# A change to a kernel

A Trainium2 kernel in raw Bass. Each change is traced through the code before it is run; then its result is given, and at the end why.

## The kernel

This version passes the check below. Parts that the changes do not touch are left out, as marked.

~~~python
import math
from contextlib import ExitStack, contextmanager
import numpy as np
import concourse.bass as bass
from concourse import mybir
F32 = mybir.dt.float32
F32R = mybir.dt.float32r
U8 = mybir.dt.uint8
U32 = mybir.dt.uint32
I32 = mybir.dt.int32
ALU = mybir.AluOpType
ACT = mybir.ActivationFunctionType
# ... lines 13 to 45 left out
        def sem(name):
            made.append(ctx.enter_context(nc.semaphore(f"{prefix}_{name}")))
            return made[-1]
# ... lines 49 to 54 left out
def conditioning(nc, t, g):
    with semaphores(nc, "c") as sem, ExitStack() as ctx:
# ... lines 57 to 97 left out
        def _(pe):
            def columns(bank, j, w, col, x):
                for k in range(KD):
                    last = nc.tensor.matmul(bank[:, j * B:(j + 1) * B], w[:, k, col * P:(col + 1) * P],
                                            x[:, k, :], start=(k == 0), stop=(k == KD - 1))
                return last
            def row(bank, w, c0, n, x):
                for k in range(KD):
                    last = nc.tensor.matmul(bank[0:B, 0:n], x[:, k, :], w[:, k, c0:c0 + n],
# ... lines 107 to 127 left out
            for n, bank in enumerate((ps[1], ps[2], ps[3])):
                last = row(bank, ada2, 512 * n, 512, h1)
# ... lines 130 to 193 left out
def split_weights(nc, engines, stage, sems, pieces, centre=None):
# ... lines 195 to 204 left out
    def scalar_share():
        for n, (src, hi, lo, c) in enumerate(pieces):
# ... lines 207 to 210 left out
            nc.scalar.activation(flat(hi), stage[:, n % 2, 0:w], ACT.Copy).then_inc(hi_done, 1)
    def vector_share():
        seen = 0
        for n, (src, hi, lo, c) in enumerate(pieces):
# ... lines 215 to 227 left out
            if lo is None:
                dve.sem_inc(lo_done, 1)
# ... lines 230 to 232 left out
class Attention:
    def __init__(self, name, heads, d, scale, gated, norm, eps):
# ... lines 235 to 240 left out
        self.vw = heads * self.vd
        self.oc = heads * self.vd // P
        self.vpiece = min(512, self.vw)
        self.vpieces = TT * self.vw // self.vpiece
# ... lines 245 to 250 left out
        turns = [("qk", c) for c in range(self.chunks)] + [("v", n) for n in range(self.vpieces)]
# ... lines 252 to 256 left out
                turns.append(("ln", 0))
            if self.qknorm and step + 2 < self.units:
                turns.append(("norm", step + 2))
        if len(turns) % 2:
            turns.append(("spare", 0))
        self.turns = turns
def o_row(a, u, h):
    return 64 * h if a.d == 64 else 64 * (u % 2) + 32 * h
def o_rows(a, u):
    return slice(64 * (u % 2), 64 * (u % 2) + 64) if a.vd == 32 else slice(0, P)
class Residual:
    def __init__(self, nc, dve, nm, n, s, bufs, g, eps):
        self.nc, self.dve, self.nm, self.n, self.s, self.bufs, self.g, self.eps = nc, dve, nm, n, s, bufs, g, eps
    def take(self, i, outs, gate, ready):
        nc, dve, s, (y, y2, stats, mv, ve, rstd, y_bias) = self.nc, self.dve, self.s, self.bufs
        dve.wait_ge(*ready)
        if self.nm[:2] in ("L0", "L2"):
            for t0, k, view in outs:
                if self.nm[:2] == "L2":
                    other = y_bias[:].unsqueeze(1).to_broadcast([P, k, D])
                else:
                    other = gate(t0, k)
                ins = nc.vector.tensor_tensor(y[:, t0:t0 + k, :], view, other, ALU.add if self.nm[:2] == "L2" else ALU.mult)
                ins.then_inc(s["taken"], 1)
            dve.wait_ge(s["taken"], len(outs) * (i + 1))
            return
        dve.wait_ge(s["xh"], i + 1) if self.nm[:2] == "L1" else None
        for t0, k, view in outs:
            tile = self.g["x"][:, bass.ds(i * self.n + t0, k), :]
            nc.vector.tensor_tensor(tile, view, tile, ALU.add).then_inc(s["taken"], 1)
        dve.wait_ge(s["taken"], len(outs) * (i + 1))
    def moments(self, i):
        nc, dve, s, n, (y, y2, stats, mv, ve, rstd, y_bias) = self.nc, self.dve, self.s, self.n, self.bufs
        if self.nm[:2] != "L2":
            return
        for j in range(n):
            nc.vector.bn_stats(stats[:, j, :], y[:, j, :]).then_inc(s["step"], 1)
        dve.wait_ge(s["step"], (2 * n + 2) * i + n)
        dve.sem_inc(s["passed"], 1)
        for j in range(n):
            nc.vector.bn_aggr(mv[:, j, :], stats[:, j, :]).then_inc(s["step"], 1)
        dve.wait_ge(s["step"], (2 * n + 2) * i + 2 * n)
        nc.vector.tensor_scalar(ve[:, 0:n], mv[:, 0:n, 1], self.eps, None, ALU.add).then_inc(s["ve2"], 1)
    def add(self, i, gate):
        nc, dve, s, n, (y, y2, stats, mv, ve, rstd, y_bias) = self.nc, self.dve, self.s, self.n, self.bufs
        if self.nm[:2] in ("L1", "L3"):
            return
        if self.nm[:2] == "L2":
            dve.wait_ge(s["rstd2"], i + 1)
            for j in range(n):
                ins = nc.vector.tensor_scalar(y2[:, j, :], y[:, j, :], mv[:, j, 0:1], rstd[:, j:j + 1],
                                              ALU.subtract, ALU.mult)
            ins.then_inc(s["step"], 1)
            dve.wait_ge(s["step"], (2 * n + 2) * i + 2 * n + 1)
            shaped = lambda v: v.rearrange("p (b t) d -> p b t d", t=TT)
            nc.vector.tensor_tensor(shaped(y[:, 0:n, :]), shaped(y2[:, 0:n, :]), gate, ALU.mult).then_inc(s["step"], 1)
            dve.wait_ge(s["step"], (2 * n + 2) * i + 2 * n + 2)
        dve.wait_ge(s["xh"], i + 1)
        tiles = self.g["x"][:, bass.ds(i * n, n), :]
        nc.vector.tensor_tensor(tiles, y[:, 0:n, :], tiles, ALU.add).then_inc(s["done"], 1)
def attention(nc, t, g, a):
    qknorm, masked = a.qknorm, a.name == "L2a"
    nm, C, U, HN, OC = a.name, a.chunks, a.units, a.hn, a.oc
    NR = len(a.turns)
    AT = {turn: n for n, turn in enumerate(a.turns)}
    bank_of = lambda *turn: ring[AT[turn] % 2]
    NB = 3
    KR = 4 if qknorm else C
    COPY = a.turns[1] if C == 8 else a.turns[0]
    FOLD, HIGH, LOW = a.turns[3:6] if C == 8 else a.turns[1:4]
# ... lines 327 to 332 stand in the diff
        sb = lambda n, s, d=F32: ctx.enter_context(nc.sbuf_tensor(f"{nm}_{n}", s, d))
        pb = lambda n: ctx.enter_context(nc.psum_tensor(f"{nm}_{n}", [P, 512], F32))
        ring = [pb("ring0"), pb("ring1")]
        s_ps = [pb("s0"), pb("s1")]
        st_ps = [pb("st0"), pb("st1")]
        o_ps, sum_ps = pb("o"), pb("sum")
        QW = a.heads * a.d
        wq = [sb(f"wq{j}", [P, KD, QW], F32R) for j in range(2)]
        wk = [sb(f"wk{j}", [P, KD, QW], F32R) for j in range(2)]
        wv = [sb(f"wv{j}", [P, KD, a.vw], F32R) for j in range(2)]
        wo = [sb(f"wo{j}", [P, OC, D], F32R) for j in range(2)]
        means = sb("means", [P, 16])
        xt = [sb(f"xt{j}", [P, KD, N], F32R) for j in range(2)]
        stats = sb("stats", [P, TT, 6])
        mv = sb("mv", [P, TT, 2])
        ve = sb("ve", [P, TT])
        rstd = sb("rstd", [P, TT])
        q32 = None if qknorm else sb("q32", [P, C, N])
        k_hi = sb("k_hi", [P, KR, N], F32R)
        k_lo = sb("k_lo", [P, KR, N], F32R)
        v = sb("v", [P, TT, a.vw])
        q_hi = sb("q_hi", [P, NB, 512], F32R)
        q_lo = sb("q_lo", [P, NB, 512], F32R)
        mx = sb("mx", [P, 4])
        shift = sb("shift", [P, 2, 512], F32R)
        prob = sb("prob", [P, 2, TT, 512])
        stage = prob[:].rearrange("p s t n -> p s (t n)")
        sums = sb("sums", [P, N])
        rsum = sb("rsum", [a.heads, N])
        rsum_hi, rsum_lo = sb("rsum_hi", [P, N], F32R), sb("rsum_lo", [P, N], F32R)
        spread = sb("spread", [P, OC * P], F32R)
        o_raw = sb("o_raw", [P, OC, N])
        o32 = sb("o32", [P, 2, 2 * N])
        y, y2 = (o32[:, j, :].rearrange("p (t d) -> p t d", d=D) for j in range(2))
        xm, xn = o32[:, 0, :].rearrange("p (k n) -> p k n", n=N), y2
        o_hi = sb("o_hi", [P, OC, N], F32R)
        o_lo = sb("o_lo", [P, OC, N], F32R)
        gate = y_bias = None
        if not qknorm:
            gate = sb("gate", [P, 2, D])
        if masked:
            y_bias = sb("y_bias", [P, D])
        if qknorm:
            raw = sb("raw", [P, C, 512])
            sq = sb("sq", [P, 512])
            rq_hi, rq_lo = sb("rq_hi", [P, 512], F32R), sb("rq_lo", [P, 512], F32R)
            qn = sb("qn", [P, 512])
            lnv, rstdq = qn[0:a.heads, :], sq[0:a.heads, :]
            eps_col = sb("eps_col", [P, 1])
        rstd2, ve2 = sb("rstd2", [P, TT]), sb("ve2", [P, TT])
        if masked:
            mask_u8 = sb("mask_u8", [P, TT, B], U8)
            kbias = sb("kbias", [P, TT])
            key_bias = sb("key_bias", [P, TT, B])
            mrow_u8 = sb("mrow_u8", [P, 2, B, N], U8)
            mrow = sb("mrow", [P, 512], F32R)
        landed = [sem("landed0"), sem("landed1")]
        hi_done, lo_done, centred = sem("hi_done"), sem("lo_done"), sem("centred")
        pre, consts = sem("pre"), sem("consts")
        stats_done, aggr_done, ve_done, rstd_done, xn_done = (sem(x) for x in ("stats", "aggr", "ve", "rstd", "xn"))
        xm_done, xhi_done, xlo_done = sem("xm"), sem("xhi"), sem("xlo")
        pe_first = sem("pe_first")
        turn_done, turn_free = sem("turn_done"), sem("turn_free")
        q32_done, khi_done = sem("q32"), sem("khi")
        qhi_done, qlo_done = sem("qhi"), sem("qlo")
        s_done, mx_done, shift_done = sem("s_done"), sem("mx"), sem("shift")
        st_done, p_done, pv_done = sem("st"), sem("p"), sem("pv")
# ... lines 400 to 406 stand in the diff
        rqhi_done, rqlo_done, qn_done, kn_done = (sem(x) for x in ("rqhi", "rqlo", "qn", "kn"))
        ve2_done, rstd2_done, passed_dve = sem("ve2"), sem("rstd2"), sem("passed_dve")
        mask_in, mrow_done, kb_done = sem("mask_in"), sem("mrow"), sem("kb")
        q_of = lambda c: raw[:, c, 0:N] if qknorm else q32[:, c, :]
        pieces = []
        part = lambda w, k, c0, c1: w[k * P:(k + 1) * P, c0:c1]
        for w_dram, dst, width in ((t[nm + "_wq"], wq, QW), (t[nm + "_wk"], wk, QW), (t[nm + "_wv"], wv, a.vw)):
            for k in range(KD):
                centred_piece = qknorm and dst is not wv
                pieces.append((w_dram[k * P:(k + 1) * P, :], dst[0][:, k, :], dst[1][:, k, :], centred_piece))
        for c in range(0, OC, 4):
            n = min(4, OC)
            pieces.append((t[nm + "_wo"][c * P:(c + n) * P, :].rearrange("(c p) n -> p c n", p=P),
                           wo[0][:, c:c + n, :], wo[1][:, c:c + n, :], False))
        pieces.append((t["spread_" + nm], spread[:], None, False))
        NP_ = len(pieces)
        block = ctx.enter_context(nc.Block())
        loader = lambda sp=None, act=None, dve=None: split_weights(
            nc, (sp, act, dve), stage, (landed, hi_done, lo_done), pieces, (means, centred))
        @block.sync
        def _(sp):
            if masked:
                sp.dma_start(mask_u8[:], t["mask_t"].bitcast(U8).rearrange("(k p) b -> p k b", p=P)).then_inc(mask_in, 16)
                for h in range(2):
                    sp.dma_start(mrow_u8[0:1, h, :, :], t["mask"].bitcast(U8).partition_broadcast(1)).then_inc(mask_in, 16)
            loader(sp=sp)[0]()
            if a.gated:
                at = GATE_AT[nm]
                for j in range(2):
                    sp.dma_start(gate[:, j, :], t["gate_rows"][at + j, 0, :].partition_broadcast(P)).then_inc(gate_in, 16)
            elif nm == "L1a":
                sp.dma_start(gate[:, 0, :], t["L1_cond_proj_b"].partition_broadcast(P)).then_inc(gate_in, 16)
            if nm == "L2a":
                sp.dma_start(y_bias[:], t["L2_cond_proj_b"].partition_broadcast(P)).then_inc(gate_in, 16)
            if a.gated:
                extra = 16 if nm == "L2a" else 0
                with sp.Fori(0, B - 1) as i:
                    sp.wait_ge(ep_done, i + 1)
                    for j in range(2):
                        sp.dma_start(gate[:, j, :], t["gate_rows"][at + j, bass.ds(i + 1, 1), :].squeeze(0).partition_broadcast(P)).then_inc(gate_in, 16)
        @block.gpsimd
        def _(pool):
            def gated_wait(s, val):
                pool.wait_ge(s, val)
                pool.sem_inc(passed, 1)
            for rows in [rsum_hi, rsum_lo] + ([rq_hi, rq_lo] if qknorm else []) + ([mrow] if masked else []):
                nc.gpsimd.memset(rows[:].bitcast(F32), 0.0).then_inc(pre, 1)
            def token_rstd(i):
                gated_wait(ve_done, i + 1)
                nc.gpsimd.tensor_tensor(rstd[:], ve[:], g["mhalf"][:, 0:TT], ALU.pow).then_inc(rstd_done, 1)
            if a.norm:
                token_rstd(0)
            def tail(j):
                if a.gated or nm == "L1a":
                    gated_wait(gate_in, (32 * j + 32 + (16 if nm == "L2a" else 0)) if a.gated else 16)
                    gated_wait(xn_done, j + 1)
                    tiles, row = g["x"][:, bass.ds(j * TT, TT), :], gate[:, 1 if a.gated else 0, :]
                    nc.gpsimd.tensor_tensor(tiles, tiles, row.unsqueeze(1).to_broadcast([P, TT, D]), ALU.add).then_inc(xh_done, 1)
                if nm == "L2a":
                    gated_wait(ve2_done, j + 1)
                    nc.gpsimd.tensor_tensor(rstd2[:], ve2[:], g["mhalf"][:, 0:TT], ALU.pow).then_inc(rstd2_done, 1)
            def next_tokens(i):
                if a.norm:
                    token_rstd(i + 1)
            def gains(i):
                col = lambda n: cols[:, COL_AT[n]:COL_AT[n] + 1]
                for c in range(C):
                    gated_wait(qn_done, i * C + c + 1)
                    nc.gpsimd.tensor_scalar(raw[:, c, N:2 * N], qn[:, N:2 * N], col("kn_g2"), col("kn_b2"), ALU.mult, ALU.add)\
                        .then_inc(kn_done, 1)
                    nc.gpsimd.tensor_scalar(q_of(c), qn[:, 0:N], col("qn_g2"), col("qn_b2"), ALU.mult, ALU.add)\
                        .then_inc(q32_done, 1)
                    if c == a.ln_step - 2 and not final_batch(i):
                        next_tokens(i)
            final_batch = lambda i: isinstance(i, int) and i == B - 1
            if qknorm:
                gains(0)
                with pool.Fori(1, B - 1) as i:
                    gains(i)
                gains(B - 1)
            else:
                next_tokens(0)
                with pool.Fori(1, B - 1) as i:
                    if a.one:
                        next_tokens(i)
                    tail(i - 1)
                    if not a.one:
                        next_tokens(i)
                tail(B - 2)
                tail(B - 1)
        @block.scalar
        def _(act):
            def tail_rows(j):
                act.wait_ge(rsum_done, j + 1)
                nc.scalar.activation(rsum_hi[0:a.heads, :], rsum[:], ACT.Copy).then_inc(rsum_hi_done, 1)
            def x_hi(i):
                act.wait_ge(xm_done, i + 1)
                nc.scalar.activation(xt[0][:], xm[:], ACT.Copy).then_inc(xhi_done, 1)
            def over(j, n):
                act.wait_ge(on_done, j * a.pieces + n + 1)
                if a.one:
                    for c in range(2):
                        vb = COL_AT["L1_cond_v_b"] + c
                        ins = nc.scalar.activation(o_hi[:, c, :], o32[:, 0, c * N:(c + 1) * N], ACT.Identity, bias=cols[:, vb:vb + 1])
                else:
                    ins = nc.scalar.activation(o_hi[:, 2 * n:2 * n + 2, :].rearrange("p c n -> p (c n)"), o32[:, n % 2, :], ACT.Copy)
                ins.then_inc(ohi_done, 1)
            def body(i, first, final):
                for kind, c in a.turns:
                    if not first and (kind, c) == HIGH:
                        tail_rows(i - 1)
# ... lines 518 to 523 stand in the diff
                    act.wait_ge(turn_done, i * NR + AT["qk", c] + 1)
                    if qknorm:
                        nc.scalar.activation(raw[:, c, :], bank[:], ACT.Copy).then_inc(raw_done, 1)
                        if c >= 1:
                            act.wait_ge(var_done, i * C + c)
                        nc.scalar.activation(sq[:], bank[:], ACT.Square).then_inc(sq_done, 1)
                    elif nm == "L1a":
                        qb, kb = COL_AT["L1_cond_q_b"] + c, COL_AT["L1_cond_k_b"] + c
                        nc.scalar.activation(q32[:, c, :], bank[:, 0:N], ACT.Identity, bias=cols[:, qb:qb + 1]).then_inc(q32_done, 1)
                        nc.scalar.activation(k_hi[:, c, :], bank[:, N:2 * N], ACT.Identity, bias=cols[:, kb:kb + 1]).then_inc(khi_done, 1)
                    else:
                        nc.scalar.activation(q32[:, c, :], bank[:, 0:N], ACT.Copy).then_inc(q32_done, 1)
                        nc.scalar.activation(k_hi[:, c, :], bank[:, N:2 * N], ACT.Copy).then_inc(khi_done, 1)
                if qknorm:
                    act.wait_ge(var_done, i * C + C)
                    nc.scalar.activation(lnv[:], st_ps[0][0:a.heads, :], ACT.Ln, bias=eps_col[0:a.heads, 0:1], scale=1.0 / a.d).then_inc(ln_done, 1)
                    act.wait_ge(ln_done, i + 1)
                    nc.scalar.activation(rstdq[:], lnv[:], ACT.Exp, scale=-0.5).then_inc(rq_done, 1)
                    act.wait_ge(rq_done, i + 1)
                    nc.scalar.activation(rq_hi[0:a.heads, :], rstdq[:], ACT.Copy).then_inc(rqhi_done, 1)
                def k_high(c):
                    act.wait_ge(kn_done, i * C + c + 1)
                    nc.scalar.activation(k_hi[:, c % KR, :], raw[:, c, N:2 * N], ACT.Copy).then_inc(khi_done, 1)
                def mask_q(u):
                    if a.one:
                        act.wait_ge(q32_done, i * C + C)
                        nc.scalar.activation(q_hi[:, 0, :], q32[:].rearrange("p c n -> p (c n)"), ACT.Copy).then_inc(qhi_done, 1)
                        return
                    c = 2 * u // a.per_chunk
                    act.wait_ge(q32_done, i * C + c + 1)
                    for h in range(2):
                        m = (2 * u + h) % a.per_chunk
                        ins = nc.scalar.activation(q_hi[:, u % NB, h * N:(h + 1) * N], q_of(c), ACT.Copy,
                                                   scale=g["hmask"][:, MASK0 + m:MASK0 + m + 1])
                    ins.then_inc(qhi_done, 1)
                def exp(u):
                    for kt in range(TT):
                        act.wait_ge(st_done, 2 * (i * U + u) + kt + 1)
                        if u >= 2 and kt == 0:
                            act.wait_ge(pv_done, i * U + u - 1)
                        bias = kbias[:, kt:kt + 1] if masked else 0.0
                        nc.scalar.activation(prob[:, u % 2, kt, 0:HN * N], st_ps[kt][:, 0:HN * N], ACT.Exp,
                                             scale=a.scale, bias=bias).then_inc(p_done, 1)
                if not qknorm:
                    mask_q(0)
                for n in LATE:
                    if not first:
                        over(i - 1, n)
                def outputs(u):
                    rows = o_rows(a, u)
                    act.wait_ge(pv_done, i * U + u + 1)
                    if a.one:
                        nc.scalar.activation(o_raw[:].rearrange("p c n -> p (c n)"), o_ps[:], ACT.Copy).then_inc(o_done, 1)
                    else:
                        nc.scalar.activation(o_raw[rows, u // a.upc, :], o_ps[rows, 0:N], ACT.Copy).then_inc(o_done, 1)
                if qknorm:
                    k_high(0)
                    mask_q(0)
                    k_high(1)
                for step in range(U + 3):
                    if step >= 3:
                        outputs(step - 3)
                    if step + 1 < U:
                        mask_q(step + 1)
                    if 1 <= step <= U:
                        exp(step - 1)
                    if qknorm and step + 2 < U:
                        k_high(step + 2)
                    if step == LN_STEP and not final:
                        x_hi(i + 1)
# ... lines 594 to 605 left out
        def _(pe):
# ... lines 607 to 611 left out
            def transposes(bank):
                for k in range(KD):
                    for tt in range(TT):
                        last = nc.tensor.transpose(bank[:, k * N + tt * P:k * N + (tt + 1) * P],
                                                   xn[:, tt, k * P:(k + 1) * P], g["ident"][:])
# ... lines 617 to 621 left out
            def variances(i, c):
                pe.wait_ge(sq_done, i * C + c + 1)
                mm(st_ps[0][0:32, :], g["pair_sel"][:, 30 - 2 * c:62 - 2 * c], sq[:], start=(c == 0), stop=(c == C - 1),
                   skip_group_check=True).then_inc(var_done, 1)
            def take(i, *turn):
                pe.wait_ge(turn_free, i * NR + AT[turn] + 1)
                return bank_of(*turn)
# ... lines 629 to 631 left out
            def over(j, n):
                bank = s_ps[n % 2]
# ... lines 634 to 637 left out
                for h in range(2):
                    c = 2 * n + h
                    mm(bank[:, h * N:(h + 1) * N], spread[:, c * P:(c + 1) * P], rsum_hi[:], start=True, stop=False)
                    last = mm(bank[:, h * N:(h + 1) * N], spread[:, c * P:(c + 1) * P], rsum_lo[:], start=False, stop=True)
                last.then_inc(over_done, 1)
            def project(j, tiles=range(TT)):
                pe.wait_ge(olo_done, (j + 1) * a.pieces)
                for tt in tiles:
                    for c in range(OC):
                        last = three(o_ps[:, tt * D:(tt + 1) * D],
                                     [o[:, c, tt * P:(tt + 1) * P] for o in (o_hi, o_lo)],
                                     [w[:, c, :] for w in wo], c == 0, c == OC - 1)
                    last.then_inc(out_done, 1)
            def body(i, first, final):
                def unused(n):
                    pe.wait_ge(turn_done, i * NR + n)
                    pe.sem_inc(turn_done, 1)
                pe.wait_ge(xlo_done, i + 1)
                for kind, c in a.turns:
                    if (kind, c) == FOLD and not first:
                        fold_sums(i - 1)
                    for n in OVER.get((kind, c), []):
                        if not first:
                            over(i - 1, n)
                    if kind == "qk":
                        bank = take(i, kind, c)
                        for part, w in ((0, wq), (1, wk)):
                            for k in range(KD):
                                last = three(bank[:, part * N:(part + 1) * N],
                                             [w[j][:, k, c * P:(c + 1) * P] for j in range(2)],
                                             [xt[j][:, k, :] for j in range(2)], k == 0, k == KD - 1)
                        last.then_inc(turn_done, 1)
                        if qknorm and c >= 1:
                            variances(i, c - 1)
                    elif kind == "v":
                        if qknorm and c == 0:
                            variances(i, C - 1)
                        tt, c0 = c * a.vpiece // a.vw, c * a.vpiece % a.vw
                        if first and c == 0:
                            pe.wait_ge(lo_done, NP_)
                        bank = take(i, kind, c)
                        for k in range(KD):
                            last = three(bank[:, 0:a.vpiece],
                                         [xt[j][:, k, tt * P:(tt + 1) * P] for j in range(2)],
                                         [wv[j][:, k, c0:c0 + a.vpiece] for j in range(2)], k == 0, k == KD - 1)
                        last.then_inc(turn_done, 1)
# ... lines 684 to 686 left out
                def qk_scale(c):
                    bank = take(i, "norm", c)
                    if c == 0:
                        pe.wait_ge(rqlo_done, i + 1)
                    mm(bank[:], spread[:, c * P:(c + 1) * P], rq_hi[:], start=True, stop=False)
                    mm(bank[:], spread[:, c * P:(c + 1) * P], rq_lo[:], start=False, stop=True).then_inc(turn_done, 1)
                def scores(u):
# ... lines 694 to 700 left out
                    for qt in range(TT):
                        if masked:
                            mm(s_ps[qt][:], g["ones_r"][:], mrow[:], start=True, stop=False, skip_group_check=True)
                        for h in range(HN):
                            if a.one:
                                for c in range(C):
                                    last = mm(s_ps[qt][:, 0:N], q_hi[:, 0, c * N + qt * P:c * N + (qt + 1) * P],
                                              k_hi[:, c, :], start=(c == 0), stop=(c == C - 1))
# ... lines 709 to 714 left out
                def scores_t(u):
                    pe.wait_ge(qlo_done, i * U + u + 1)
                    if qknorm:
                        pe.wait_ge(klo_done, i * C + u + 1)
                    for kt in range(TT):
# ... lines 720 to 723 left out
                        if a.one:
                            for c in range(C):
# ... lines 726 to 734 left out
                def weighted(u):
                    if u or not first:
                        pe.wait_ge(o_done, i * U + u)
                    if u == 0 and not first:
                        pe.wait_ge(rsum_done, i)
                        pe.wait_ge(taken, i)
                    def products(kt, h):
                        hd = HN * u + h
                        ps = prob[:, u % 2, kt, h * N:(h + 1) * N]
                        if a.one:
                            for c in range(C):
# ... lines 746 to 776 left out
                for step in range(U + 2):
# ... lines 778 to 781 left out
                    if step == LN_STEP and final:
                        unused(AT["ln", 0])
                    elif step == LN_STEP:
                        bank = take(i, "ln", 0)
                        pe.wait_ge(xn_done, i + 2)
                        transposes(bank).then_inc(turn_done, 1)
# ... lines 788 to 793 left out
                if ("spare", 0) in AT:
                    unused(NR - 1)
# ... lines 796 to 804 left out
        def _(dve):
# ... lines 806 to 808 left out
            def moments(j):
                if not a.norm:
                    return
                for tt in range(TT):
                    V.bn_stats(stats[:, tt, :], tile(j * TT + tt)).then_inc(stats_done, 1)
                for tt in range(TT):
                    dve.wait_ge(stats_done, TT * j + tt + 1)
                    dve.sem_inc(passed_dve, 1)
                    V.bn_aggr(mv[:, tt, :], stats[:, tt, :]).then_inc(aggr_done, 1)
# ... lines 818 to 825 left out
            def normalise(j):
# ... lines 827 to 830 left out
                for tt in range(TT):
                    if a.norm == "rms":
                        ins = V.tensor_scalar(xn[:, tt, :], tile(j * TT + tt), rstd[:, tt:tt + 1], None, ALU.mult)
                    else:
                        ins = V.tensor_scalar(xn[:, tt, :], tile(j * TT + tt), mv[:, tt, 0:1], rstd[:, tt:tt + 1],
                                              ALU.subtract, ALU.mult)
                ins.then_inc(xn_done, 1)
            def modulate(j, bank):
                for k in range(KD):
                    if nm == "L2a":
                        ins = V.tensor_copy(xm[:, k, :], bank[:, k * N:(k + 1) * N])
                    else:
                        at = MOD_AT[nm]
                        ins = V.tensor_scalar(xm[:, k, :], bank[:, k * N:(k + 1) * N], column(at + k, j),
# ... lines 845 to 849 left out
            dve.sem_inc(turn_free, 2)
# ... lines 851 to 877 left out
                V.tensor_tensor(o32[:, n % 2, :], o_raw[:, 2 * n:2 * n + 2, :].rearrange("p c n -> p (c n)"), s_ps[n % 2][:], ALU.mult)\
                    .then_inc(on_done, 1)
            def o_low(j, n):
                dve.wait_ge(ohi_done, j * a.pieces + n + 1)
                if a.one:
                    for c in range(2):
                        vb = COL_AT["L1_cond_v_b"] + c
                        ins = V.scalar_tensor_tensor(o_lo[:, c, :], o32[:, 0, c * N:(c + 1) * N], cols[:, vb:vb + 1],
                                                     o_hi[:, c, :].bitcast(F32), ALU.add, ALU.subtract)
                else:
                    pair = lambda o: o[:, 2 * n:2 * n + 2, :].rearrange("p c n -> p (c n)")
                    ins = V.tensor_tensor(pair(o_lo), o32[:, n % 2, :], pair(o_hi).bitcast(F32), ALU.subtract)
                ins.then_inc(olo_done, 1)
            res = Residual(nc, dve, nm, TT, {"step": ep_step, "taken": taken, "done": ep_done, "xh": xh_done, "ve2": ve2_done,
                                             "rstd2": rstd2_done, "passed": passed_dve},
                           (y, y2, stats, mv, ve2, rstd2, y_bias), g, a.eps)
            gates_at = lambda j: (gate_in, 32 * j + 32 + (16 if nm == "L2a" else 0))
            the_gate = lambda k: gate[:, 0, :].unsqueeze(1).to_broadcast([P, k, D])
            def take_projection(j):
                dve.wait_ge(out_done, TT * (j + 1))
                dve.wait_ge(olo_done, (j + 1) * a.pieces)
                res.take(j, [(0, TT, o_ps[:].rearrange("p (t d) -> p t d", d=D))], lambda t0, k: the_gate(k),
                         gates_at(j) if a.gated else (out_done, TT * (j + 1)))
            def finish(j):
                res.moments(j)
                res.add(j, the_gate(TT).unsqueeze(1) if a.gated else None)
            def body(i, first, final):
                def unused(n):
                    dve.wait_ge(turn_free, i * NR + n + 2)
                    dve.sem_inc(turn_free, 1)
                if masked and not first:
                    dve.wait_ge(pv_done, i * U)
                if masked:
                    V.tensor_copy(kbias[:], key_bias[:, :, bass.ds(i, 1)].squeeze(2)).then_inc(kb_done, 1)
                    V.tensor_scalar(mrow[0:1, :].rearrange("o (h n) -> o h n", h=2), mrow_u8[0:1, :, bass.ds(i, 1), :].squeeze(2),
                                    1.0, 1.0e30, ALU.subtract, ALU.mult).then_inc(mrow_done, 1)
                owed = []
                def pay(keep=0):
                    while len(owed) > keep and not first:
                        o_low(i - 1, owed.pop(0))
                for n, (kind, c) in enumerate(a.turns):
                    if a.one and not final and n == 0:
                        moments(i + 1)
                    if a.one and not final and (kind, c) == ("v", 0):
                        normalise(i + 1)
                    bank = ring[n % 2]
                    if (kind, c) == COPY and not first:
                        copy_sums(i - 1)
                    if (kind, c) == FOLD and not first:
                        sums_over(i - 1)
                    if (kind, c) == LOW and not first:
                        tail_rows(i - 1)
                    for m in OVER.get((kind, c), []):
                        if not first:
                            pay(1)
                            over(i - 1, m)
                            owed.append(m)
                    if kind == "qk" and qknorm:
                        dve.wait_ge(sq_done, i * C + c + 1)
                        dve.wait_ge(raw_done, i * C + c + 1)
                        dve.sem_inc(turn_free, 1)
                    elif kind == "qk":
                        dve.wait_ge(khi_done, i * C + c + 1)
                        if nm == "L1a":
                            kb = COL_AT["L1_cond_k_b"] + c
                            ins = V.scalar_tensor_tensor(k_lo[:, c, :], bank[:, N:2 * N], cols[:, kb:kb + 1],
                                                         k_hi[:, c, :].bitcast(F32), ALU.add, ALU.subtract)
                        else:
                            ins = V.tensor_tensor(k_lo[:, c, :], bank[:, N:2 * N], k_hi[:, c, :].bitcast(F32),
                                                  ALU.subtract)
# ... lines 948 to 955 stand in the diff
                        over(i - 1, m)
                        owed.append(m)
                pay()
                if qknorm:
                    dve.wait_ge(rqhi_done, i + 1)
                    V.tensor_tensor(rq_lo[0:a.heads, :], rstdq[:], rq_hi[0:a.heads, :].bitcast(F32), ALU.subtract).then_inc(rqlo_done, 1)
                def q_low(u):
                    dve.wait_ge(qhi_done, i * U + u + 1)
                    if a.one:
                        V.tensor_tensor(q_lo[:, 0, :], q32[:].rearrange("p c n -> p (c n)"),
                                        q_hi[:, 0, :].bitcast(F32), ALU.subtract).then_inc(qlo_done, 1)
                        return
                    if u >= NB:
                        dve.wait_ge(st_done, 2 * (i * U + u - NB) + 2)
                    for h in range(2):
                        m = MASK0 + (2 * u + h) % a.per_chunk
                        ins = V.scalar_tensor_tensor(q_lo[:, u % NB, h * N:(h + 1) * N], q_of(2 * u // a.per_chunk),
                                                     g["hmask"][:, m:m + 1],
                                                     q_hi[:, u % NB, h * N:(h + 1) * N].bitcast(F32),
                                                     ALU.mult, ALU.subtract)
                    ins.then_inc(qlo_done, 1)
                def maxes(u):
                    if u or not first:
                        dve.wait_ge(shift_done, i * U + u)
                    for qt in range(TT):
                        dve.wait_ge(s_done, 2 * (i * U + u) + qt + 1)
                        V.tensor_reduce(mx[:, 0:2 * HN].rearrange("p (h q) -> p h q", q=2)[:, :, qt],
                                        s_ps[qt][:, 0:HN * N].rearrange("p (h n) -> p h n", h=HN), AX.X, ALU.max)\
                            .then_inc(mx_done, 1)
                    dve.wait_ge(mx_done, 2 * (i * U + u) + 2)
                    if u >= 2:
                        dve.wait_ge(st_done, 2 * (i * U + u) - 2)
                    n = 2 * HN
                    V.tensor_tensor(shift[:, u % 2, 0:HN * N].rearrange("p (b q) -> p b q", q=P),
                                    g["neg_ident"][:].unsqueeze(1).to_broadcast([P, n, P]),
                                    mx[:, 0:n].unsqueeze(2).to_broadcast([P, n, P]), ALU.mult).then_inc(shift_done, 1)
                def qk_scaled(c):
                    bank = bank_of("norm", c)
                    dve.wait_ge(turn_done, i * NR + AT["norm", c] + 1)
                    if c or not first:
                        dve.wait_ge(q32_done, i * C + c)
                    V.tensor_tensor(qn[:], raw[:, c, :], bank[:], ALU.mult).then_inc(qn_done, 1)
                    dve.wait_ge(qn_done, i * C + c + 1)
                    dve.sem_inc(turn_free, 1)
                def k_low(c):
                    dve.wait_ge(khi_done, i * C + c + 1)
                    V.tensor_tensor(k_lo[:, c % KR, :], raw[:, c, N:2 * N], k_hi[:, c % KR, :].bitcast(F32), ALU.subtract).then_inc(klo_done, 1)
                if qknorm:
                    qk_scaled(0)
                    qk_scaled(1)
                    k_low(0)
                q_low(0)
                for step in range(U + 2):
                    if step < U:
                        maxes(step)
                    if step == LN_STEP and not final:
                        dve.wait_ge(turn_done, i * NR + AT["ln", 0] + 1)
                        modulate(i + 1, bank_of("ln", 0))
                        dve.wait_ge(xm_done, i + 2)
                        dve.sem_inc(turn_free, 1)
                    elif step == LN_STEP:
                        unused(AT["ln", 0])
                    if qknorm and step + 2 < U:
                        qk_scaled(step + 2)
                    if step + 1 < U:
                        q_low(step + 1)
                    if qknorm and step + 1 < U:
                        k_low(step + 1)
                    if step == 0 and not first:
# ... lines 1025 to 1037 left out
                if ("spare", 0) in AT:
                    unused(NR - 1)
# ... lines 1040 to 1054 left out
def mlp(nc, t, g, nm, norm, eps):
    gated = nm != "L1m"
    late = nm == "L2m"
    with semaphores(nc, nm) as sem, ExitStack() as ctx:
# ... lines 1059 to 1080 left out
        passed_dve, taken = sem("passed_dve"), sem("taken")
# ... lines 1082 to 1113 left out
        def _(pool):
            def gated_wait(s, val):
                pool.wait_ge(s, val)
                pool.sem_inc(passed, 1)
# ... lines 1118 to 1146 left out
        def _(act):
            b1 = COL_AT[{"L0m": "L0_cond_b1", "L1m": "L1_cond_mlp_b1", "L2m": "L2_cond_fc1_b"}[nm]]
            def x_hi(j):
                act.wait_ge(xm_done, j + 1)
                nc.scalar.activation(xt[0][:], xm[:], ACT.Copy).then_inc(xhi_done, 1)
            x_hi(0)
            loader(act=act)[1]()
            def body(i, more):
                for m in range(MC):
# ... lines 1156 to 1161 left out
                    nc.scalar.activation(h[0][:, m, :], h32[:, m % 2, :], ACT.Copy).then_inc(hhi_done, 1)
# ... lines 1163 to 1168 left out
        def _(pe):
# ... lines 1170 to 1174 left out
            def transposes(j):
                pe.wait_ge(xn_done, j + 1)
                for k in range(KD):
                    for tt in range(T4):
                        last = nc.tensor.transpose(tp_ps[k][:, tt * P:(tt + 1) * P], xn[:, tt, k * P:(k + 1) * P],
# ... lines 1180 to 1183 left out
            def body(i, more):
# ... lines 1185 to 1194 left out
                for m in range(MC):
                    pe.wait_ge(hlo_done, MC * i + m + 1)
                    for tt in range(T4):
                        last = three(down_ps[tt][:, 0:D], [x[:, m, tt * P:(tt + 1) * P] for x in h],
# ... lines 1199 to 1206 left out
        def _(dve):
            V = nc.vector
            tile = lambda j: g["x"][:, bass.ds(j, 1), :].squeeze(1)
            def normalise(j):
                if not norm:
                    for tt in range(T4):
                        ins = V.tensor_copy(xn[:, tt, :], tile(j * T4 + tt))
                    ins.then_inc(xn_done, 1)
                    return
                for tt in range(T4):
                    V.bn_stats(stats[:, tt, :], tile(j * T4 + tt)).then_inc(stats_done, 1)
                for tt in range(T4):
                    dve.wait_ge(stats_done, T4 * j + tt + 1)
                    dve.sem_inc(passed_dve, 1)
                    V.bn_aggr(mv[:, tt, :], stats[:, tt, :]).then_inc(aggr_done, 1)
# ... lines 1222 to 1230 left out
                for tt in range(T4):
                    if norm == "rms":
                        ins = V.tensor_scalar(xn[:, tt, :], tile(j * T4 + tt), rstd[:, tt:tt + 1], None, ALU.mult)
                    else:
                        ins = V.tensor_scalar(xn[:, tt, :], tile(j * T4 + tt), mv[:, tt, 0:1], rstd[:, tt:tt + 1],
# ... lines 1236 to 1251 left out
            dve.sem_inc(down_free, 1)
            res = Residual(nc, dve, nm, T4, {"step": ep_step, "taken": taken, "done": ep_done, "xh": xh_done, "ve2": ve2_done,
# ... lines 1254 to 1258 left out
            def body(i, first, more):
# ... lines 1260 to 1274 left out
                dve.sem_inc(down_free, 1)
# ... lines 1276 to 1290 left out
def route(nc, t, g, out, moe):
    with semaphores(nc, "r") as sem, ExitStack() as ctx:
# ... lines 1293 to 1347 left out
        def _(act):
            with act.Fori(0, IT // 2) as pair:
                for s in range(2):
                    act.wait_ge(tp_done, 2 * pair + s + 1)
                    nc.scalar.activation(xt[:, s, 1, :], tp_ps[1][:], ACT.Copy).then_inc(xt2_done, 1)
        @block.tensor
        def _(pe):
            mm = nc.tensor.matmul
            pe.wait_ge(const_in, 80)
            def transposes(i, s):
                pe.wait_ge(xs_done, i + 1)
                for k in range(KD):
                    for tt in range(T4):
                        last = nc.tensor.transpose(tp_ps[k][:, tt * P:(tt + 1) * P], xs[:, s, tt, k * P:(k + 1) * P],
                                                   g["ident"][:])
                last.then_inc(tp_done, 1)
            def logits(i, s):
                for tt in range(T4):
                    for k in range(KD):
                        last = mm(lg_ps[s][:, tt * E:(tt + 1) * E], xt[:, s, k, tt * P:(tt + 1) * P], wg[:, k, :],
# ... lines 1368 to 1398 left out
        def _(dve):
# ... lines 1400 to 1443 left out
            def search(n):
# ... lines 1445 to 1453 left out
                dve.sem_inc(passed, 1)
# ... lines 1455 to 1508 left out
def experts(nc, t, g, out, moe):
    nm = "moe"
    with semaphores(nc, nm) as sem, ExitStack() as ctx:
# ... lines 1512 to 1537 left out
        def _(sp):
            sp.dma_start(b2[:], t["L3_cond_b2s"][0, :].partition_broadcast(P)).then_inc(b2_in, 16)
            sp.sem_inc(w1_lo, 1)
            sp.sem_inc(w2_lo, 1)
# ... lines 1542 to 1549 left out
        def _(pool):
            def gated_wait(s, val):
                pool.wait_ge(s, val)
                pool.sem_inc(passed, 1)
# ... lines 1554 to 1562 left out
            def body(e, first, more):
# ... lines 1564 to 1569 left out
                pool.sem_inc(y2_free, 1)
# ... lines 1571 to 1587 left out
        def _(act):
            b1 = COL_AT["L3_cond_b1s"]
            def x_hi(e):
                act.wait_ge(xm_done, e + 1)
                nc.scalar.activation(xt[0][:], xm[:], ACT.Copy).then_inc(xhi_done, 1)
            def body(e, more):
                for m in range(MC):
# ... lines 1595 to 1600 left out
                    nc.scalar.activation(h[0][:, m, :], h32[:, m % 2, :], ACT.Copy).then_inc(hhi_done, 1)
                if more:
                    act.wait_ge(w1_in, 16 * e + 16)
                    nc.scalar.activation(w1[0][:], stage1[:], ACT.Copy).then_inc(w1_hi, 1)
# ... lines 1605 to 1607 left out
                    nc.scalar.activation(w2[0][:], stage2[:], ACT.Copy).then_inc(w2_hi, 1)
            act.sem_inc(w1_hi, 1)
            act.sem_inc(w2_hi, 1)
# ... lines 1611 to 1653 left out
        def _(dve):
            V = nc.vector
            def normalise(e):
# ... lines 1657 to 1660 left out
                for s in range(SC):
                    dve.wait_ge(stats_done, SC * e + s + 1)
                    dve.sem_inc(passed_dve, 1)
# ... lines 1664 to 1710 left out
            dve.sem_inc(down_free, 1)
# ... lines 1712 to 1717 left out
def program(nc, t, out, stop=None):
    with ExitStack() as ctx:
        sb = lambda n, s, d=F32: ctx.enter_context(nc.sbuf_tensor(n, s, d))
        sem = lambda n: ctx.enter_context(nc.semaphore(n))
# ... lines 1722 to 1821 left out
def kernel(**inputs):
# ... lines 1823 to 1826 left out
    t = {n: nc.dram_tensor(f"in_{n}", v.shape, mybir.dt.from_np(v.dtype), kind="ExternalInput").ap()
         for n, v in arrays.items()}
    t["gate_rows"] = nc.dram_tensor("gate_rows", (NGATE, B, D), F32, kind="Internal").ap()
    t["token_rows"] = nc.dram_tensor("token_rows", (B * N, ROW), F32, kind="Internal").ap()
    out = nc.dram_tensor("out_x", (B, N, D), F32, kind="ExternalOutput").ap()
# ... lines 1832 to 1834 left out
~~~

## The check

Each version is built for the chip and then run in the instruction-level simulator with its race detector on. The run must end, and the outputs must be finite and agree with the reference within bounds. A version can fail by a data race, a semaphore race, a deadlock, NaN or inf, wrong values, a read of memory that it has not written, or a refusal by the build. The simulator fills memory that was never written with NaN and refuses most reads of bytes that still belong to an earlier tile.

## Change 1, to the kernel above

~~~diff
--- before.py
+++ after.py
@@ -327,6 +327,7 @@
     OVER = {a.turns[6 + n]: [n] for n in range(a.pieces)} if C == 8 else {}
     LATE = [] if C == 8 else range(a.pieces)
     MASK0 = 0 if a.d == 64 else 2
+    by_scalar = lambda c: C == 8 and c % 2 == 1
     LN_STEP = a.ln_step
     cols = g["cols"]
     with semaphores(nc, nm) as sem, ExitStack() as ctx:
@@ -400,7 +401,7 @@
         rsum_done, rsum_hi_done, rsum_lo_done = sem("rsum"), sem("rsum_hi"), sem("rsum_lo")
         o_done, on_done, ohi_done, olo_done = sem("o_raw"), sem("on"), sem("ohi"), sem("olo")
         klo_done, sums_done, fold_done, over_done = sem("klo"), sem("sums"), sem("fold"), sem("over")
-        out_done, taken = sem("out"), sem("taken")
+        out_done, taken, v_done = sem("out"), sem("taken"), sem("v_done")
         gate_in, ep_done, xh_done, ep_step = sem("gate_in"), sem("ep"), sem("xh"), sem("ep_step")
         passed = sem("passed")
         raw_done, sq_done, var_done, ln_done, rq_done = (sem(x) for x in ("raw", "sq", "var", "lnv", "rq"))
@@ -518,6 +519,10 @@
                     for n in OVER.get((kind, c), []):
                         if not first:
                             over(i - 1, n)
+                    if kind == "v" and by_scalar(c):
+                        tt, c0 = c * a.vpiece // a.vw, c * a.vpiece % a.vw
+                        act.wait_ge(turn_done, i * NR + AT["v", c] + 1)
+                        nc.scalar.activation(v[:, tt, c0:c0 + a.vpiece], bank_of("v", c)[:, 0:a.vpiece], ACT.Copy).then_inc(v_done, 1)
                     if kind != "qk":
                         continue
                     bank = bank_of("qk", c)
@@ -948,8 +953,13 @@
                         ins.then_inc(turn_free, 1)
                     elif kind == "v":
                         tt, c0 = c * a.vpiece // a.vw, c * a.vpiece % a.vw
-                        dve.wait_ge(turn_done, i * NR + n + 1)
-                        V.tensor_copy(v[:, tt, c0:c0 + a.vpiece], bank[:, 0:a.vpiece]).then_inc(turn_free, 1)
+                        if by_scalar(c):
+                            dve.wait_ge(v_done, i * (a.vpieces // 2) + c // 2 + 1)
+                            dve.wait_ge(turn_free, i * NR + n + 2)
+                            dve.sem_inc(turn_free, 1)
+                        else:
+                            dve.wait_ge(turn_done, i * NR + n + 1)
+                            V.tensor_copy(v[:, tt, c0:c0 + a.vpiece], bank[:, 0:a.vpiece]).then_inc(turn_free, 1)
                         pay()
                 for m in LATE:
                     if not first:
~~~

### Trace

1. Hunks in order.
- `by_scalar = lambda c: C == 8 and c % 2 == 1`: a selector for odd v pieces, only where C is 8.
- `v_done = sem("v_done")`: one more semaphore per attention block.
- ScalarE turn loop: on an odd v turn, a wait on `turn_done`, then an ACT Copy from `ring[AT % 2]` (PSUM, `a.vpiece` columns) into `v[:, tt, c0:c0 + a.vpiece]`, incrementing `v_done`.
- VectorE turn loop: on an odd v turn, the `tensor_copy` gives way to a wait on `v_done`, a wait on `turn_free` and `dve.sem_inc(turn_free, 1)`. Even pieces keep the old path.

2. Names and operand legality. `bank_of`, `AT`, `NR`, `v` and `ring` are set in `attention` before the engine functions run. `bank_of("v", c)` gives `AT[("v", c)]`, the form used by `bank_of("qk", c)`. The new branch stands before `if kind != "qk": continue`, so it is reached. The source is F32 PSUM with at most `min(512, a.vw)` columns, one 2 KiB bank. The destination is F32 SBUF. The Trainium skill's PSUM page lets ScalarE read PSUM, and this engine already copies ring banks with `ACT.Copy`. Legal.

3. Trip counts. Take C = 8, N = 256, TT = 2 and, as an example, vw = 1024: vpiece 512, vpieces 4, v turns at n = 8, 9, 10, 11. ScalarE takes c = 1 (turn 9, tt 0, columns 512:1024) and c = 3 (turn 11, tt 1, columns 512:1024). `v_done` rises by 2 per batch. VectorE waits for `i * 2 + c // 2 + 1`: 1 and 2 at i = 0, 7 and 8 at i = 3, and 2B-1 and 2B at the end. `c // 2` is 0 for c = 1 and 1 for c = 3, so each wait needs exactly its own copy. With vw = 512 there are 2 pieces, one odd, and the wait is `i + 1`. The counts agree. Only ScalarE increments `v_done`, in queue order, and the Trainium skill calls that queue strict FIFO.

4. `turn_free` arithmetic. It starts at 2 by `dve.sem_inc(turn_free, 2)` and gains one per turn, so before turn n of batch i it should be `i * NR + n + 2`. At turn 9 of batch 0 the wait is for 11: 2 plus turns 0 to 8. The increment of turn 8 comes from the completion of a `tensor_copy`; can `sem_inc` overtake it? `dve.wait_ge(turn_free, i * NR + n + 2)` holds the sequencer until that completion has arrived. Then `sem_inc` makes 12. At turn 10 the VectorE copy is issued after the `sem_inc` and makes 13 on completion. Turn 11 waits for 13 and makes 14. No wait can be met by a different increment: this is the sequence in `unused`.

5. Does the next plain increment still line up? On the qknorm path `qk_scaled(0)` ends with a bare `dve.sem_inc(turn_free, 1)` after its `qn_done` wait. The turn before it is the last v turn. With an even number of pieces that turn is now the odd one, whose increment is made by the sequencer earlier in the same program. Order is kept. On other paths the next turn is `ln`, with a wait on `xm_done` or `unused` first. Closed.

6. PSUM reuse. Can PE overwrite bank 1 while ScalarE reads it at turn 9? PE takes turn 11 with `pe.wait_ge(turn_free, i * NR + 12)`. That value needs the increment of turn 9, which VectorE makes only after `v_done`, which fires when the ACT Copy completes. So turn 11 comes after the read. Meanwhile PE writes turn 10 to ring bank 0, and VectorE reads bank 0 for c = 2. VectorE's `over` reads `s_ps`, another bank. The collision warning of the Trainium skill's PSUM page is for one bank and quadrant at one time; here turns 9 and 10 are in different banks. The start is ordered by `turn_done >= i * NR + AT + 1`, raised by the last matmul of that turn.

7. Writes to `v`. Two engines now write it. VectorE writes c = 2 at tt 1, columns 0:512, while ScalarE may write c = 1 at tt 0, columns 512:1024: disjoint bytes. Each piece is always written by the same engine across batches.

8. Overwrite before use: can ScalarE's write in batch i meet PE's `weighted` of batch i-1? ScalarE ends its previous body with `outputs(U - 1)` at step U + 2, after `act.wait_ge(pv_done, i * U + u + 1)`, so every product of the earlier batch has finished. In addition `turn_done` for the v turn is raised by a later matmul, and the Trainium skill states that matmuls complete in program order. Closed twice.

9. Read after write: what does `weighted` wait for before reading odd pieces? Some of its lines are left out. In the passing code a v copy signals only through `turn_free`, or through any later VectorE signal. `scores_t` waits on `qlo_done`, and VectorE issues `q_low` after all turns. VectorE now passes the v turn only after `v_done`, so both `turn_free` and every later VectorE signal carry the completed ScalarE write. For a middle batch, `qlo_done` of u = 0 comes after v_done = 2i + 2. Nothing is weakened.

10. Deadlock at turn 9. VectorE waits for ScalarE, and ScalarE must first pass its earlier work in that loop. With 4 output pieces OVER sits at turns 6 to 9. At turn 9 ScalarE runs `over(i - 1, 3)`, needing `on_done`; VectorE issues its own `over(i - 1, 3)` earlier in the same turn, before the v branch. Its input `over_done` comes from PE's `over` before PE's take of turn 9. VectorE's `pay(1)` asks only for earlier pieces, whose ScalarE work precedes. The full `pay()` after the v branch asks for `ohi_done` of piece 3, which ScalarE issues before its v copy. HIGH is turn 4, before any v turn. No cycle.

11. Deadlock on the qknorm path: PE at v 0 runs `variances(i, C - 1)`, needing `sq_done` for c = 7. ScalarE gives that at turn 7, before it stops at turn 9. ScalarE's `Ln` and `rq_hi` now follow turn 11, and PE needs `rqlo_done` only in `qk_scale`, after the v turns; VectorE needs `rqhi_done` only after its turn loop. In the first batch `pe.wait_ge(lo_done, NP_)` depends on the loader. Where the ScalarE and VectorE bodies call it is left out, but PE's qk turns, which ScalarE and VectorE already wait for in those bodies, read loaded weights. Nothing closes a loop.

12. Other blocks. Where C is not 8, `by_scalar` is false and both branches are the old code; `v_done` stays unused. Values: an F32 to F32 copy on either engine, with no scale or bias, so numerics hold. One semaphore is added to some sixty in this block, against the 256 on the core, of which some are reserved.

13. Weighing. No step left a fault. The riskiest new access is ScalarE's read of the ring bank with PE's write two turns later; `dve.wait_ge(v_done, i * (a.vpieces // 2) + c // 2 + 1)` ahead of the `turn_free` increment closes it. The `turn_free` ordering is closed by the wait at `n + 2`. The forecast is that the version passes.

Verdict before the run: it passes the check (chance of passing: 93 in 100).

### Result

The version passed the check.

## Why change 1 passed

A near version failed with a semaphore race:

~~~text
SemaphoreRace: DVE (I-2400) increments semaphore 128:L0a_turn_free from 10 to 11 and is not ordered after PE (I-1004)'s wait for it >= 10, which can be met by DVE (I-2398) (incremented it to 10) and also by this update: on hardware the wait may pass after either.
~~~

From that version to this one:

~~~diff
--- before.py
+++ after.py
@@ -328,5 +328,5 @@
     LATE = [] if C == 8 else range(a.pieces)
     MASK0 = 0 if a.d == 64 else 2
-    by_scalar = lambda c: C == 8 and c % 2 == 0
+    by_scalar = lambda c: C == 8 and c % 2 == 1
     LN_STEP = a.ln_step
     cols = g["cols"]
@@ -956,4 +956,5 @@
                         if by_scalar(c):
                             dve.wait_ge(v_done, i * (a.vpieces // 2) + c // 2 + 1)
+                            dve.wait_ge(turn_free, i * NR + n + 2)
                             dve.sem_inc(turn_free, 1)
                         else:
~~~

The weak point is the `turn_free` count at an odd v piece. VectorE no longer increments it by a completing copy; `dve.sem_inc(turn_free, 1)` does so without touching the datapath. The Trainium skill's PSUM page says that sequencer instructions wait only for earlier ones to be dispatched. At turn 9 of batch 0, `v_done` orders ScalarE's copy, not VectorE's previous instruction.

The added `dve.wait_ge(turn_free, i * NR + n + 2)` settles it: at n = 9, i = 0 it waits for 11, so turn 8's `tensor_copy` has counted before 12 is made.

The near version lacked that wait and gave ScalarE even pieces. With C = 8 its first bare increment is turn 8: 2 + 8 qk turns = 10, then 11, the step I-2400 makes. PE's wait for 10 fits `take` at turn 9 (9 + 1). I-2398 is likely the last `k_lo` instruction, which reads ring bank 1 at turn 7. Were the bare increment first, PE could refill bank 1 under that read (not run). The rule, from the message: an increment that could also meet a wait must be ordered after that wait, or, as the added line does, after the increments that the wait counts.

Moving to odd pieces alone leaves the same gap behind turn 8's copy; likely still a race (not run).

On a chip. No chip run of this version is shown, and a pass in the simulator leaves that open.

The trace in hindsight. The forecast was right. Step 4 decided it: it asked whether `sem_inc` can overtake the copy's increment and closed that with the wait at `i * NR + n + 2`, giving 11, 12, 13, 14; these recount correctly. Step 6's take of turn 11 at 12 and bank 1 also hold. Steps 6 and 7 picture VectorE at c = 2 while ScalarE is at c = 1; that overlap cannot occur, since VectorE reaches c = 2 only after `v_done` for c = 1. The pairs that can overlap are c = 0 with 1 and c = 2 with 3, which also use different banks and disjoint columns of `v`, so the conclusions stand. Step 3's vw = 1024 was a declared example. Steps 5, 8, 9 and 10 rest partly on left-out lines: the later turn order, where `pv_done` is raised, the waits in `weighted`, and those in PE's `over`. Step 11 treats a qknorm path whose C is not printed. The pass settles these doubts for the simulator: no race and no deadlock was reported there.

To carry over. When a copy that signals by its completion is replaced by a wait on another engine plus a bare `sem_inc` on the same semaphore, check that the sequencer first waits for that semaphore's previous value, or that the bare increment is otherwise ordered after each wait it could also meet or after the increments that wait counts, since the other engine's signal does not by itself order the previous instruction's increment.
